# A change to a kernel

A Trainium2 kernel in Tile for eight cores. Each change is traced through the code before it is run; then its result is given, and at the end why.

## The reference

~~~python
import numpy as np
import jax
import jax.numpy as jnp
def _softmax(x, axis=-1):
    return jax.nn.softmax(x, axis=axis)
def _gelu(x):
    return jax.nn.gelu(x, approximate=True)
def _silu(x):
    return jax.nn.silu(x)
def _sigmoid(x):
    return jax.nn.sigmoid(x)
def _layernorm(x, axis=-1, eps=1e-05):
    m = jnp.mean(x, axis=axis, keepdims=True)
    v = jnp.var(x, axis=axis, keepdims=True)
    return (x - m) / jnp.sqrt(v + eps)
def _scatter_add(tgt, idx, src, axis=0):
    return tgt.at[idx].add(src)
def _segment_sum(src, seg, n):
    return jax.ops.segment_sum(src, seg, n)
kernel_name = 'mk_adaln_ffn_d1_seqx_r4_ec64cc'
def setup_float32(seed: int=0):
    np.random.seed(seed)
    _w = jnp.asarray
    def _rec_inputs():
        import jax
        import jax.numpy as jnp
        _rk = jax.random.key(0)
        x = -0.000125 + 0.9999 * jax.random.normal(jax.random.fold_in(_rk, 1), (64, 64, 1024), jnp.float32)
        _lenS = 64 - jax.random.randint(jax.random.fold_in(_rk, 7), (64,), 0, max(1, 64 // 4) + 1, jnp.int32)
        _lenS2 = 64 - jax.random.randint(jax.random.fold_in(_rk, 8), (64,), 0, max(1, 64 // 4) + 1, jnp.int32)
        cond_128 = 0.0061147 + 1.02565 * jax.random.normal(jax.random.fold_in(_rk, 11), (64, 128), jnp.float32)
        fside_S_0 = -0.022604 + 0.987366 * jax.random.normal(jax.random.fold_in(_rk, 12), (64,), jnp.float32)
        return (x, cond_128, fside_S_0)
    x, cond_128, fside_S_0 = _rec_inputs()
    def _L0_cond_setup():
        import jax, jax.numpy as jnp
        import numpy as np
        from jax import lax
        N, C_IN, L = (32, 64, 1024)
        C_OUT, K, GROUPS = (64, 9, 4)
        C_DIM, PAD, STRIDE = (128, 4, 1)
        key = jax.random.key(0)
        k1, k2, k3, k4, k5 = jax.random.split(key, 5)
        x = jax.random.normal(k1, (N, C_IN, L), dtype=jnp.float32)
        c = jax.random.normal(k2, (N, C_DIM), dtype=jnp.float32)
        weight = jax.random.normal(k3, (C_OUT, C_IN // GROUPS, K), dtype=jnp.float32)
        c_weight = jax.random.normal(k4, (C_OUT, C_DIM), dtype=jnp.float32)
        bias = jax.random.normal(k5, (C_OUT,), dtype=jnp.float32)
        return {'x': x, 'c': c, 'weight': weight, 'c_weight': c_weight, 'bias': bias}
    _L0_cond_all = _L0_cond_setup()
    _L0_cond_in = {k: v for k, v in _L0_cond_all.items() if k in ('weight', 'c_weight')}
    del _L0_cond_all
    def _L0_ffn_setup():
        import jax, jax.numpy as jnp
        import numpy as np
        B, S, D = (4, 512, 1024)
        NUM_EXPERTS, TOP_K = (3, 2)
        def _expert_outputs(h, w1, b1, w2, b2):
            pre = jnp.einsum('bsd,edf->ebsf', h, w1) + b1[:, None, None, :]
            act = jnp.stack([jnp.tanh(pre[0]), jax.nn.gelu(pre[1], approximate=False), jax.nn.silu(pre[2])])
            return jnp.einsum('ebsf,efd->ebsd', act, w2) + b2[:, None, None, :]
        key = jax.random.key(0)
        ks = jax.random.split(key, 8)
        scale_in = 1.0 / np.sqrt(D)
        scale_gate = 1.0 / np.sqrt(D + 1)
        return {'h': jax.random.normal(ks[0], (B, S, D), dtype=jnp.float32), 'gate_w': jax.random.uniform(ks[1], (D + 1, NUM_EXPERTS), minval=-scale_gate, maxval=scale_gate, dtype=jnp.float32), 'gate_b': jnp.zeros((NUM_EXPERTS,), dtype=jnp.float32), 'w1': jax.random.uniform(ks[2], (NUM_EXPERTS, D, D), minval=-scale_in, maxval=scale_in, dtype=jnp.float32), 'b1': jnp.zeros((NUM_EXPERTS, D), dtype=jnp.float32), 'w2': jax.random.uniform(ks[3], (NUM_EXPERTS, D, D), minval=-scale_in, maxval=scale_in, dtype=jnp.float32), 'b2': jnp.zeros((NUM_EXPERTS, D), dtype=jnp.float32)}
    _L0_ffn_all = _L0_ffn_setup()
    _L0_ffn_in = {k: v for k, v in _L0_ffn_all.items() if k in ('gate_w', 'gate_b', 'w1', 'b1', 'w2', 'b2')}
    del _L0_ffn_all
    return {'x': x, 'cond_128': cond_128, 'fside_S_0': fside_S_0, 'L0_cond_weight': _L0_cond_in['weight'], 'L0_cond_c_weight': _L0_cond_in['c_weight'], 'L0_ffn_gate_w': _L0_ffn_in['gate_w'], 'L0_ffn_gate_b': _L0_ffn_in['gate_b'], 'L0_ffn_w1': _L0_ffn_in['w1'], 'L0_ffn_b1': _L0_ffn_in['b1'], 'L0_ffn_w2': _L0_ffn_in['w2'], 'L0_ffn_b2': _L0_ffn_in['b2']}
def reference_float32(x, cond_128, fside_S_0, L0_cond_weight, L0_cond_c_weight, L0_ffn_gate_w, L0_ffn_gate_b, L0_ffn_w1, L0_ffn_b1, L0_ffn_w2, L0_ffn_b2):
    import jax
    import jax.numpy as jnp
    def _L0_cond_ref(x, c, weight, c_weight, bias):
        import jax, jax.numpy as jnp
        import numpy as np
        from jax import lax
        N, C_IN, L = (32, 64, 1024)
        C_OUT, K, GROUPS = (64, 9, 4)
        C_DIM, PAD, STRIDE = (128, 4, 1)
        out = lax.conv_general_dilated(x, weight, window_strides=(STRIDE,), padding=[(PAD, PAD)], dimension_numbers=('NCH', 'OIH', 'NCH'), feature_group_count=GROUPS)
        ctx = jnp.einsum('nd,od->no', c, c_weight)
        out = out + ctx[:, :, None] + bias[None, :, None]
        return out
    def _L0_ffn_ref(h, gate_w, gate_b, w1, b1, w2, b2):
        import jax, jax.numpy as jnp
        import numpy as np
        B, S, D = (4, 512, 1024)
        NUM_EXPERTS, TOP_K = (3, 2)
        def _expert_outputs(h, w1, b1, w2, b2):
            pre = jnp.einsum('bsd,edf->ebsf', h, w1) + b1[:, None, None, :]
            act = jnp.stack([jnp.tanh(pre[0]), jax.nn.gelu(pre[1], approximate=False), jax.nn.silu(pre[2])])
            return jnp.einsum('ebsf,efd->ebsd', act, w2) + b2[:, None, None, :]
        b, s, d = h.shape
        vision_len = int(s * 0.3)
        text_strength = jnp.mean(jnp.abs(h[:, vision_len:, :]), axis=(1, 2), keepdims=True)
        vision_strength = jnp.mean(jnp.abs(h[:, :vision_len, :]), axis=(1, 2), keepdims=True)
        modality_ratio = text_strength / (vision_strength + 1e-08)
        modality_ratio = jnp.broadcast_to(modality_ratio, (b, s, 1))
        router_input = jnp.concatenate([h, modality_ratio], axis=-1)
        gate_logits = router_input @ gate_w + gate_b
        gate_scores = jax.nn.softmax(gate_logits, axis=-1)
        top_val, top_idx = jax.lax.top_k(gate_scores, TOP_K)
        top_val = top_val / (jnp.sum(top_val, axis=-1, keepdims=True) + 1e-08)
        expert_out = _expert_outputs(h, w1, b1, w2, b2)
        moe_out = jnp.zeros_like(h)
        batch_idx = jnp.arange(b)
        for i in range(TOP_K):
            j = top_idx[:, 0, i]
            out_i = expert_out[j, batch_idx]
            moe_out = moe_out + top_val[..., i:i + 1] * out_i
        return moe_out
    x = x + _L0_ffn_ref(_L0_cond_ref(x, cond_128, L0_cond_weight, L0_cond_c_weight, fside_S_0), L0_ffn_gate_w, L0_ffn_gate_b, L0_ffn_w1, L0_ffn_b1, L0_ffn_w2, L0_ffn_b2)
    return x
_drawn_inputs = setup_float32
def setup_float32(seed=0):
    import zlib
    import numpy as np
    out = dict(_drawn_inputs(seed))
    spreads = {'L0_ffn_gate_b': (0.0, 0.504), 'L0_ffn_b1': (0.0, 0.798), 'L0_ffn_b2': (0.0, 0.1)}
    factors = {}
    for name, (base, spread) in spreads.items():
        noise = np.random.default_rng([zlib.crc32(name.encode()), seed]).standard_normal(out[name].shape)
        drawn = base * np.exp(spread * noise) if base else spread * noise
        out[name] = jnp.asarray(drawn.astype(out[name].dtype))
    for name, factor in factors.items():
        out[name] = (out[name] * factor).astype(out[name].dtype)
    return out
def setup_inputs():
    return {k: jnp.asarray(v).astype(jnp.bfloat16) for k, v in setup_float32(0).items()}
def reference(**inputs):
    out = reference_float32(**{k: v.astype(jnp.float32) for k, v in inputs.items()})
    return jax.tree.map(lambda v: v.astype(jnp.bfloat16), out)
~~~

## The kernel

This version passes the check below.

~~~python
import ml_dtypes
import numpy as np
from concourse import mybir, bass
from concourse.libnrt import TRN2_NUM_CORES_PER_NODE as NODE, PhysicalAddress, get_dma_mask_from_physical, logical_to_physical_core_id
from concourse.kernels.custom_comms.operand import DstId, remote_transfer
from concourse.kernels.custom_comms.mesh import tile_mesh_allgather_device
I32 = mybir.dt.int32
ET = mybir.EngineType
BF = mybir.dt.bfloat16
F32 = mybir.dt.float32
ALU = mybir.AluOpType
ACT = mybir.ActivationFunctionType
AX = mybir.AxisListType
def input_shard_spec():
    ax = ("core_a", "core_b", "hbm")
    return {"x": (ax, None, None), "cond_128": (ax, None)}
def consts():
    c = np.zeros((128, 192), np.float32)
    c[:, 0:128] = np.eye(128)
    k = c[:, 128:]
    k[:, 0:8] = np.arange(8)
    k[:8, 8:16] = np.triu(np.ones((8, 8)), 1)
    k[:, 16:24] = 1
    k[:, 24:33] = [0, 0, 0, 2, 2, 2, 1, 1, 1]
    k[:8, 33] = np.arange(8)
    k[:, 34] = np.arange(128) % 64
    k[:, 35:38] = np.arange(3)
    k[:, 38:46] = [2, 2, 4, 4, 6, 6, 8, 8]
    k[:, 46:50] = [1, 3, 5, 7]
    k[:, 56] = np.arange(128) // 16 % 2 == 0
    k[:, 57] = np.arange(128) // 16 % 2 == 1
    q = np.arange(128) % 32
    k[:, 58] = (q >= 4) & (q < 8)
    k[:, 59] = (q < 4) * 1.0 - k[:, 58]
    k[:, 60:64] = (q < 8)[:, None] & (q[:, None] % 4 == np.arange(4))
    return c.astype(ml_dtypes.bfloat16)
def cores(arm):
    lg = arm.logical % NODE
    ph = lambda q: logical_to_physical_core_id(q, arm.node_id_4, trn_type="TRN2")
    return lg % 8, ph(lg), lambda r: ph(lg - lg % 8 + r)
def kernel(tc, ins, outs):
    nc = tc.nc
    x, cond, cbias = ins["x"], ins["cond_128"], ins["fside_S_0"]
    cw, ccw = ins["L0_cond_weight"], ins["L0_cond_c_weight"]
    gw, gb = ins["L0_ffn_gate_w"], ins["L0_ffn_gate_b"]
    w1, b1, w2, b2 = ins["L0_ffn_w1"], ins["L0_ffn_b1"], ins["L0_ffn_w2"], ins["L0_ffn_b2"]
    out = outs[0]
    const_d = nc.inline_tensor(consts(), name="const_c")
    V = nc.vector
    OK = "the indices are computed in range"
    def load_regs(ap, eng, hi):
        return nc.values_load_multi_w_load_instructions(ap, engines=[eng], min_val=0, max_val=hi, skip_runtime_bounds_check_because=OK)[1]
    man = tc.manual_schedule()
    man.__enter__()
    with tc.sbuf_pool(name="cst", bufs=1) as cst, tc.sbuf_pool(name="wk", bufs=2) as wk:
        w1p_cm = tc.sbuf_pool(name="w1p", bufs=1)
        w1p = w1p_cm.__enter__()
        wn = cst.tile([64, 16, 9], BF, name="wn")
        nc.sync.dma_start(out=wn[:], in_=cw[:, :, :])
        cb = cst.tile([128, 192], BF, name="cb")
        nc.sync.dma_start(out=cb[:], in_=const_d[:])
        ident = cb[:, 0:128]
        xp = cst.tile([128, 4, 1040], BF, name="xp", tag="xp")
        warm = cst.tile([128, 512], BF, name="warm")
        V.memset(warm[:], 0.0)
        ones = cst.tile([128, 1], F32, name="ones")
        V.memset(ones[:], 1.0)
        V.memset(xp[:, :, 0:4], 0.0)
        V.memset(xp[:, :, 1028:1040], 0.0)
        hush = cst.tile([128, 2], F32, name="hush")
        nc.scalar.activation(hush[:, 0:1], ones[:], ACT.Exp)
        for p in range(4):
            nc.sync.dma_start(out=xp[:, p, 4:1028], in_=x[2 * p:2 * p + 2].rearrange("n c l -> (n c) l"))
        ccn = cst.tile([64, 128], BF, name="ccn")
        nc.gpsimd.dma_start(out=ccn[:], in_=ccw[:, :])
        cn = cst.tile([8, 128], BF, name="cn")
        nc.gpsimd.dma_start(out=cn[:], in_=cond[:, :])
        biasb = cst.tile([1, 64], BF, name="biasb")
        nc.gpsimd.dma_start(out=biasb[:], in_=cbias[:].unsqueeze(0))
        gwm = cst.tile([128, 8, 3], BF, name="gwm")
        nc.gpsimd.dma_start(out=gwm[:], in_=gw[0:1024, :].rearrange("(m s) e -> m s e", s=8))
        gwl = cst.tile([128, 3], BF, name="gwl")
        nc.gpsimd.dma_start(out=gwl[:], in_=gw[1024:1025, :].to_broadcast([128, 3]))
        gbb = cst.tile([128, 3], BF, name="gbb")
        nc.gpsimd.dma_start(out=gbb[:], in_=gb[:].unsqueeze(0).to_broadcast([128, 3]))
        W1 = []
        for hf in range(2):
            W1.append(w1p.tile([128, 3, 8, 512], BF, name=f"w1_{hf}"))
            for e in range(3):
                nc.sync.dma_start(out=W1[hf][:, e], in_=w1[e, :, 512 * hf:512 * hf + 512].rearrange("(m s) f -> m s f", s=8))
            if hf == 0:
                b1b = cst.tile([128, 3, 1024], BF, name="b1b")
                nc.sync.dma_start(out=b1b[:], in_=b1[:, :].unsqueeze(0).to_broadcast([128, 3, 1024]))
        hT = cst.tile([128, 8, 8, 64], BF, name="hT", tag="hT")
        h0lo = cst.tile([128, 8, 8], BF, name="h0lo")
        h0f = cst.tile([128, 8, 8], F32, name="h0f")
        A = cst.tile([128, 8, 2], F32, name="A")
        ctx = cst.tile([128, 64], BF, name="ctx")
        ones1 = cst.tile([1, 128], BF, name="ones1")
        cTr = cst.tile([128, 4, 32], BF, name="cTr")
        sel = cst.tile([128, 4, 128], BF, name="sel", tag="at00")
        wr = cst.tile([128, 9, 64], BF, name="wr")
        hs = cst.tile([128, 8, 8, 64], BF, name="hs")
        info = cst.tile([8, 1], F32, name="info")
        infb = cst.tile([8, 18], BF, name="infb")
        ir = cst.tile([1, 3, 8], I32, name="ir")
        ip = cst.tile([1, 4, 2], I32, name="ip")
        ohx = cst.tile([8, 8, 64], BF, name="ohx")
        with tc.psum_pool(name="pa", bufs=1) as pa:
            T = [pa.tile([128, 2, 512], F32, name=f"T{i}") for i in range(4)]
            wa, wb = T[2], T[3]
            def heat(n):
                for _ in range(n):
                    nc.tensor.matmul(T[1][:, 1, :], warm[:, 0:128], warm[:], start=True, stop=True)
            wm = cst.tile([64, 9, 2, 16], BF, name="wm")
            ck = cst.tile([128, 64], F32, name="ck")
            V.tensor_copy(ck[:], cb[:, 128:192])
            for c in range(2):
                V.tensor_scalar(out=wm[:, :, c, :], in0=wn[:].rearrange("o i k -> o k i"), scalar1=ck[0:64, 56 + c:57 + c], scalar2=None, op0=ALU.mult)
            heat(8)
            V.memset(cTr[:], 0.0)
            V.memset(ones1[:], 1.0)
            B = cst.tile([8, 3], F32, name="B")
            M = cst.tile([8, 3], F32, name="M")
            H = cst.tile([8, 2, 4], F32, name="H")
            Lo = cst.tile([8, 3], F32, name="Lo")
            V.memset(B[:], 0.0)
            V.memset(M[:, 0:1], 6.0)
            V.memset(M[:, 2:3], 7.0)
            V.memset(H[:], 0.0)
            od = cst.tile([8, 2, 3, 8], F32, name="od")
            V.memset(od[:], 0.0)
            V.memset(Lo[:], 0.0)
            V.tensor_copy(infb[:, 17:18], ck[0:8, 33:34])
            V.tensor_copy(sel[:], cb[:, 188:192].unsqueeze(2).to_broadcast([128, 4, 128]))
            nc.tensor.matmul(wb[:, 1, 0:64], ccn[:], ident[0:64, 0:64], start=True, stop=True)
            nc.tensor.matmul(wb[:, 1, 64:72], cn[:], ident[0:8, 0:8], start=True, stop=True)
            for k in range(9):
                for r in range(4):
                    ps = T[2 + k // 5][32 * r:32 * r + 32, 0, 64 * (k % 5):64 * (k % 5) + 64]
                    nc.tensor.matmul(ps, wm[:, 8 - k].rearrange("o c i -> o (c i)"), ident[0:64, 0:64], start=True, stop=True, skip_group_check=True, tile_position=(0, 32 * r))
            heat(4)
            V.tensor_copy(wr[:, 0:5, :], wa[:, 0, 0:320].rearrange("p (k c) -> p k c", c=64))
            nc.scalar.copy(wr[:, 5:9, :], wb[:, 0, 0:256].rearrange("p (k c) -> p k c", c=64))
            cwT = cst.tile([128, 64], BF, name="cwT")
            chi = cst.tile([128, 64], BF, name="chi")
            clo = cst.tile([128, 64], F32, name="clo")
            nc.scalar.copy(cwT[:], wb[:, 1, 0:64])
            for h in range(2):
                nc.scalar.copy(cTr[:, h:4:2, 0:8].rearrange("m i (g p) -> m i g p", g=2), wb[:, 1, 64:72].rearrange("m (p i) -> m i p", i=2).unsqueeze(2).to_broadcast([128, 2, 2, 4]))
            def context():
                cx = wa[:, 1, 0:64]
                nc.tensor.matmul(cx, cTr[:].rearrange("m r j -> m (r j)"), cwT[:], start=True, stop=False)
                nc.tensor.matmul(cx, ones1[:], biasb[:], start=False, stop=True)
                V.tensor_copy(chi[:], cx)
                V.tensor_scalar(out=clo[:], in0=cx, scalar1=ck[:, 58:59], scalar2=None, op0=ALU.mult)
                V.scalar_tensor_tensor(out=ctx[:], in0=chi[:], scalar=ck[:, 59:60], in1=clo[:], op0=ALU.mult, op1=ALU.add)
            for p in range(4):
                ps = T[2 * (p % 2):2 * (p % 2) + 2]
                for u in range(16):
                    if (p, u) == (0, 3):
                        context()
                    s0, s1 = max(0, u - 8), min(7, u)
                    for r in range(4):
                        nc.tensor.matmul(
                            ps[r // 2][:, r % 2, s0 * 32:(s1 + 1) * 32],
                            xp[32 * r:32 * r + 32, p, u:u + 1017:8],
                            wr[32 * r:32 * r + 32, 8 - u + s0:8 - u + s1 + 1, 32 * (r % 2):32 * (r % 2) + 32],
                            start=(u == 0), stop=False, skip_group_check=True)
                for r in range(4):
                    nc.tensor.matmul(ps[r // 2][:, r % 2, 0:256], sel[32 * r:32 * r + 32, p, :], ctx[32 * r:32 * r + 32, 32 * (r % 2):32 * (r % 2) + 32].unsqueeze(1).to_broadcast([32, 8, 32]), start=False, stop=True, skip_group_check=True)
                for n2 in range(2):
                    dst = hT[:, :, 2 * p + n2, :].rearrange("p s (h c) -> p h s c", h=2)
                    pv = ps[n2][:, :, 0:256].rearrange("p h (s c) -> p h s c", c=32)
                    if n2:
                        nc.scalar.copy(dst, pv)
                        nc.scalar.copy(h0f[:, 2 * p + 1, :], ps[1][:, 0, 0:256:32])
                        nc.scalar.copy(h0f[:, 2 * p, :], ps[0][:, 0, 0:256:32])
                    else:
                        V.tensor_copy(dst, pv)
                n = 2 * p
                junk = wk.tile([128, 8, 64], BF, name="junk", tag="t", bufs=3)
                for j, cs in enumerate((slice(0, 19), slice(19, 64))):
                    nc.scalar.activation(junk[:, :, cs], hT[:, :, n, cs], ACT.Abs, accum_out=A[:, n, j:j + 1])
                    V.tensor_reduce(out=A[:, n + 1, j:j + 1], in_=hT[:, :, n + 1, cs], op=ALU.add, axis=AX.XY, apply_absolute_value=True)
                nc.gpsimd.tensor_tensor(out=h0lo[:, n:n + 2, :], in0=h0f[:, n:n + 2, :], in1=hT[:, :, n:n + 2, 0].rearrange("p s n -> p n s"), op=ALU.subtract)
            g0, gs, RC, rows = T[0][0:8, 0, 256:259], T[0][0:8, 1, 256:258], T[1][0:8, 0, 256:262].rearrange("b (k e) -> b k e", k=2), T[1][0:1, 1, 256:280].rearrange("a (k b) -> a k b", k=3)
            for s in range(8):
                nc.tensor.matmul(g0, hT[:, s, :, 0], gwm[:, s, :], start=(s == 0), stop=False, skip_group_check=True)
            for s in range(8):
                nc.tensor.matmul(g0, h0lo[:, :, s], gwm[:, s, :], start=False, stop=(s == 7), skip_group_check=True)
            for j in range(2):
                nc.tensor.matmul(gs[:, j:j + 1], A[:, :, j], ones[:], start=True, stop=True)
            def heat2(n):
                for _ in range(n):
                    nc.tensor.matmul(T[0][:, 1, 0:256], warm[:, 0:128], warm[:, 0:256], start=True, stop=True)
            heat2(6)
            iota, tri, one8 = ck[0:8, 0:8], cb[0:8, 136:144], cb[0:8, 144:152]
            L = cst.tile([8, 3], F32, name="L")
            d = cst.tile([8, 8], F32, name="d")
            V.tensor_tensor(out=L[:], in0=g0, in1=gbb[0:8, :], op=ALU.add)
            V.tensor_scalar(out=d[:, 0:1], in0=gs[:, 0:1], scalar1=1.0 / (19 * 1024), scalar2=1e-8, op0=ALU.mult, op1=ALU.add)
            V.tensor_scalar(out=d[:, 1:2], in0=gs[:, 1:2], scalar1=1.0 / (45 * 1024), scalar2=None, op0=ALU.mult)
            V.tensor_scalar(out=L[:], in0=L[:], scalar1=d[:, 0:1], scalar2=None, op0=ALU.mult)
            V.reciprocal(d[:, 2:3], d[:, 0:1])
            V.scalar_tensor_tensor(out=L[:], in0=gwl[0:8, :], scalar=d[:, 1:2], in1=L[:], op0=ALU.mult, op1=ALU.add)
            V.tensor_tensor(out=info[:, 0:1], in0=d[:, 1:2], in1=d[:, 2:3], op=ALU.mult)
            Q = cst.tile([8, 3, 2], F32, name="Q")
            L0 = L[:, 0:1].to_broadcast([8, 2])
            V.tensor_tensor(out=Q[:, 0, :], in0=L0, in1=L[:, 1:3], op=ALU.is_ge)
            V.tensor_tensor(out=Q[:, 1:3, 0], in0=L0, in1=L[:, 1:3], op=ALU.is_lt)
            V.tensor_tensor(out=Q[:, 1, 1:2], in0=L[:, 1:2], in1=L[:, 2:3], op=ALU.is_ge)
            V.tensor_tensor(out=Q[:, 2, 1:2], in0=L[:, 1:2], in1=L[:, 2:3], op=ALU.is_lt)
            W = cst.tile([8, 3], F32, name="W")
            V.tensor_tensor(out=W[:], in0=Q[:, :, 0], in1=Q[:, :, 1], op=ALU.add)
            V.tensor_tensor(out=infb[:, 1:10].rearrange("b (k e) -> b k e", k=3), in0=W[:].unsqueeze(1).to_broadcast([8, 3, 3]),
                            in1=ck[0:8, 24:33].rearrange("b (k e) -> b k e", k=3), op=ALU.is_equal)
            X = infb[:, 1:4]
            nc.tensor.matmul(RC[:, 1, :], one8, X, start=True, stop=True)
            nc.tensor.matmul(RC[:, 0, :], tri, X, start=True, stop=True)
            heat2(10)
            V.tensor_copy(Lo[:, 1:2], X[:, 0:1])
            V.tensor_scalar(out=Lo[:, 0:1], in0=X[:, 0:1], scalar1=-1.0, scalar2=1.0, op0=ALU.mult, op1=ALU.add)
            lf = cst.tile([8, 3], F32, name="lf")
            lx = cst.tile([8, 3], F32, name="lx")
            t0 = cst.tile([8, 3], F32, name="t0")
            t1 = cst.tile([8, 3], F32, name="t1")
            V.tensor_tensor(out=od[:, 0], in0=RC[:, 1, :].unsqueeze(2).to_broadcast([8, 3, 8]), in1=ck[0:8, 38:46].unsqueeze(1).to_broadcast([8, 3, 8]), op=ALU.is_ge)
            V.tensor_tensor(out=od[:, 1, :, 0:4], in0=RC[:, 1, :].unsqueeze(2).to_broadcast([8, 3, 4]), in1=ck[0:8, 46:50].unsqueeze(1).to_broadcast([8, 3, 4]), op=ALU.is_equal)
            V.tensor_reduce(out=H[:, :, 1:4], in_=od[:], op=ALU.add, axis=AX.X)
            V.tensor_tensor(out=lf[:], in0=RC[:, 0, :], in1=H[:, 0, 1:4], op=ALU.is_equal)
            V.tensor_tensor(out=B[:, 1:3], in0=H[:, 0, 0:2], in1=H[:, 0, 1:3], op=ALU.add)
            V.tensor_scalar(out=M[:, 1:2], in0=H[:, 1, 1:2], scalar1=6.0, scalar2=None, op0=ALU.add)
            V.tensor_tensor(out=lx[:], in0=X, in1=lf[:], op=ALU.mult)
            V.tensor_tensor(out=t0[:], in0=RC[:, 0, :], in1=B[:], op=ALU.add)
            V.tensor_tensor(out=lf[:], in0=lf[:], in1=M[:], op=ALU.mult)
            V.scalar_tensor_tensor(out=t1[:], in0=H[:, 1, 1:4], scalar=1.0, in1=Lo[:], op0=ALU.subtract, op1=ALU.add)
            V.tensor_reduce(out=d[:, 3:4], in_=lx[:], op=ALU.add, axis=AX.X)
            V.tensor_tensor(out=t0[:], in0=t0[:], in1=lf[:], op=ALU.max)
            V.tensor_scalar(out=t1[:], in0=t1[:], scalar1=-1.0, scalar2=None, op0=ALU.mult)
            V.tensor_tensor(out=t0[:], in0=t0[:], in1=X, op=ALU.mult)
            S = infb[:, 10:16].rearrange("b (k e) -> b k e", k=2)
            V.scalar_tensor_tensor(out=S[:, 0, :], in0=t1[:], scalar=d[:, 3:4], in1=Lo[:], op0=ALU.mult, op1=ALU.add)
            V.tensor_reduce(out=d[:, 4:5], in_=t0[:], op=ALU.add, axis=AX.X)
            V.tensor_tensor(out=t1[:], in0=X, in1=S[:, 0, :], op=ALU.add)
            oh = cst.tile([8, 2, 8], BF, name="oh")
            V.tensor_scalar(out=oh[:, 0, :], in0=iota, scalar1=d[:, 4:5], scalar2=None, op0=ALU.is_equal)
            V.tensor_scalar(out=oh[:, 1, :], in0=iota, scalar1=d[:, 4:5], scalar2=2.0, op0=ALU.is_equal, op1=ALU.mult)
            V.tensor_scalar(out=S[:, 1, :], in0=t1[:], scalar1=-1.0, scalar2=1.0, op0=ALU.mult, op1=ALU.add)
            nc.tensor.matmul(rows[:, 0, :], infb[:, 17:18], oh[:, 0, :], start=True, stop=True)
            for k in range(2):
                for e in range(1, 3):
                    nc.tensor.matmul(rows[:, 1 + k, :], S[:, k, e:e + 1], oh[:, e - 1, :], start=(e == 1), stop=(e == 2))
            heat2(6)
            V.tensor_copy(ip[:], rows[:, 1:3, 0:8:2].rearrange("a k p -> a p k"))
            V.tensor_copy(ir[:], rows)
            rn = load_regs(ir[0:1, 0, :], ET.DVE, 7)
            for q in range(8):
                V.tensor_copy(hs[:, :, q, :], hT[:, :, bass.ds(rn[q], 1), :].rearrange("m s n c -> m s (n c)"))
            pk = ip[:].rearrange("a p k -> a (p k)")
            re = load_regs(pk[:, 0:2], ET.PE, 2) + load_regs(pk[:, 2:8], ET.PE, 2)
            rd = load_regs(pk, ET.DVE, 2)
            rs = load_regs(ir[0:1, 0, :], ET.SP, 7)
            sa, sb = load_regs(ir[0:1, 2, 6:8], ET.SP, 2)
            V.tensor_copy(infb[:, 0:1], info[:])
            V.tensor_tensor(out=infb[:, 16:17], in0=info[:, 0:1], in1=infb[:, 0:1], op=ALU.subtract)
            V.tensor_copy(ohx[:], oh[:, 0, :].unsqueeze(2).to_broadcast([8, 8, 64]))
        lhs = lambda p, s: hs[:, s, 2 * p:2 * p + 2, :].rearrange("m n c -> m (n c)")
        one = lambda ap: ap.rearrange("m a f -> m (a f)")
        b1m = cst.tile([128, 1024], BF, name="b1m")
        for h, r in ((0, sa), (1, sb)):
            nc.sync.dma_start(out=b1m[64 * h:64 * h + 64, :], in_=b1[bass.ds(r, 1), :].to_broadcast([64, 1024]))
        w1x = []
        def load_w1x(hf):
            w1x.append(w1p.tile([128, 8, 512], BF, name=f"w1x{hf}", tag="w1x"))
            nc.sync.dma_start(out=w1x[hf][:], in_=w1[bass.ds(sb, 1), :, 512 * hf:512 * hf + 512].rearrange("a (m s) f -> m (a s) f", s=8))
        load_w1x(0)
        W2 = []
        def load_w2(dh):
            W2.append(cst.tile([128, 3, 8, 512], BF, name=f"w2_{dh}"))
            for e in range(3):
                nc.sync.dma_start(out=W2[dh][:, e], in_=w2[e, :, 512 * dh:512 * dh + 512].rearrange("(j p) d -> p j d", p=128))
        load_w2(0)
        load_w2(1)
        xr, w2x = [], []
        b2b = cst.tile([128, 3, 1024], BF, name="b2b")
        def load_rest():
            nc.sync.dma_start(out=b2b[:], in_=b2[:, :].unsqueeze(0).to_broadcast([128, 3, 1024]))
            for p in range(4):
                xr.append(wk.tile([128, 1024], BF, name="xr", bufs=4))
                for h in range(2):
                    nc.sync.dma_start(out=xr[p][64 * h:64 * h + 64, :], in_=x[bass.ds(rs[2 * p + h], 1)].rearrange("n c l -> (n c) l"))
            for dh, (tag, w) in enumerate((("hT", 512), ("xp", 520))):
                w2x.append(cst.tile([128, 8, w], BF, name=f"w2x{dh}", tag=tag))
                nc.sync.dma_start(out=w2x[dh][:, :, 0:512], in_=w2[bass.ds(sb, 1), :, 512 * dh:512 * dh + 512].rearrange("a (j p) d -> p (a j) d", p=128))
        K = cst.tile([128, 4, 3], F32, name="K")
        C = cst.tile([128, 4, 2, 3], F32, name="C")
        C2 = cst.tile([128, 4, 2], F32, name="C2")
        ti = cst.tile([128, 4, 18], F32, name="ti")
        rowf = cst.tile([128, 4], F32, name="rowf")
        def gates_mm(pz):
            gt = pz.tile([128, 4, 32], F32, name="gt", bufs=1)
            for p in range(4):
                oc = ohx[:, 2 * p:2 * p + 2, :].rearrange("b i c -> b (i c)")
                nc.tensor.matmul(gt[:, p, 0:18], oc, infb[:], start=True, stop=True)
                for s in range(8):
                    nc.tensor.matmul(gt[:, p, 20:23], lhs(p, s), gwm[:, s, :], start=(s == 0), stop=(s == 7))
            return gt
        lg = cst.tile([128, 4, 3], F32, name="lg")
        t3 = cst.tile([128, 4, 3], F32, name="t3")
        mx = cst.tile([128, 4, 1], F32, name="mx")
        E = cst.tile([128, 4, 3], F32, name="E")
        bc3 = lambda a: a.to_broadcast([128, 4, 3])
        def gates_1(gt):
            V.tensor_copy(ti[:], gt[:, :, 0:18])
            V.tensor_tensor(out=lg[:], in0=gt[:, :, 20:23], in1=gbb[:].unsqueeze(1).to_broadcast([128, 4, 3]), op=ALU.add)
            V.scalar_tensor_tensor(out=rowf[:], in0=gt[:, :, 17], scalar=64.0, in1=ck[:, 34:35].to_broadcast([128, 4]), op0=ALU.mult, op1=ALU.add)
            V.tensor_tensor(out=ti[:, :, 0:1], in0=ti[:, :, 0:1], in1=ti[:, :, 16:17], op=ALU.add)
            V.tensor_tensor(out=t3[:], in0=gwl[:].unsqueeze(1).to_broadcast([128, 4, 3]), in1=bc3(ti[:, :, 0:1]), op=ALU.mult)
            V.tensor_tensor(out=lg[:], in0=lg[:], in1=t3[:], op=ALU.add)
            V.tensor_reduce(out=mx[:], in_=lg[:], op=ALU.max, axis=AX.X)
            V.tensor_tensor(out=lg[:], in0=lg[:], in1=bc3(mx[:]), op=ALU.subtract)
            nc.scalar.activation(E[:], lg[:], ACT.Exp)
            nc.scalar.activation(hush[:, 1:2], ones[:], ACT.Tanh)
        def gates_2():
            sc = cst.tile([128, 4, 8], F32, name="sc")
            c = lambda i: sc[:, :, i:i + 1]
            e = lambda i: E[:, :, i:i + 1]
            V.tensor_tensor(out=c(1), in0=e(0), in1=e(1), op=ALU.max)
            V.tensor_tensor(out=c(0), in0=e(0), in1=e(1), op=ALU.min)
            V.tensor_reduce(out=c(3), in_=E[:], op=ALU.add, axis=AX.X)
            V.tensor_tensor(out=c(2), in0=c(1), in1=e(2), op=ALU.min)
            V.tensor_tensor(out=c(4), in0=c(1), in1=e(2), op=ALU.max)
            V.reciprocal(c(3), c(3))
            V.tensor_tensor(out=c(5), in0=c(0), in1=c(2), op=ALU.max)
            V.tensor_tensor(out=sc[:, :, 4:6], in0=sc[:, :, 4:6], in1=c(3).to_broadcast([128, 4, 2]), op=ALU.mult)
            V.scalar_tensor_tensor(out=c(6), in0=c(4), scalar=1e-8, in1=c(5), op0=ALU.add, op1=ALU.add)
            V.reciprocal(c(6), c(6))
            V.tensor_tensor(out=sc[:, :, 4:6], in0=sc[:, :, 4:6], in1=c(6).to_broadcast([128, 4, 2]), op=ALU.mult)
            V.tensor_tensor(out=K[:], in0=ti[:, :, 4:7], in1=bc3(c(4)), op=ALU.mult)
            V.tensor_tensor(out=t3[:], in0=ti[:, :, 7:10], in1=bc3(c(5)), op=ALU.mult)
            V.tensor_tensor(out=K[:], in0=K[:], in1=t3[:], op=ALU.add)
            V.tensor_tensor(out=C[:], in0=ti[:, :, 10:16].rearrange("t p (k e) -> t p k e", k=2), in1=K[:].unsqueeze(2).to_broadcast([128, 4, 2, 3]), op=ALU.mult)
            V.tensor_scalar(out=C2[:], in0=C[:, :, :, 2], scalar1=0.5, scalar2=None, op0=ALU.mult)
        every = cst.tile([128, 8, 4], F32, name="every")
        rowi = cst.tile([128, 8, 4], I32, name="rowi")
        rowj = cst.tile([128, 2, 8], I32, name="rowj")
        rowl = cst.tile([128, 3, 4], I32, name="rowl")
        def share_rows():
            tile_mesh_allgather_device(tc, every[:], rowf[:], "R p f -> S p R f", replica_groups=[list(range(8))])
        def row_index():
            for r in range(8):
                V.tensor_scalar(out=rowi[:, r, :], in0=every[:, r, :], scalar1=512.0 * r, scalar2=None, op0=ALU.add)
            V.tensor_copy(rowl[:], rowi[:, 5:8, :])
            for dh in range(2):
                V.tensor_scalar(out=rowj[:, dh], in0=rowi[:, :, 3], scalar1=2.0, scalar2=float(dh), op0=ALU.mult, op1=ALU.add)
        actT = {(p, k): cst.tile([128, 8, 128], BF, name=f"at{p}{k}", tag=f"at{p}{k}") for p in range(4) for k in range(2)}
        units = [(hf, p, k) for hf in range(2) for p in range(4) for k in range(2)]
        zt, at = {}, {}
        pz_cm = tc.psum_pool(name="pz", bufs=2)
        pz = pz_cm.__enter__()
        def l1_mm(u):
            hf, p, k = u
            z = zt[u] = pz.tile([128, 512], F32, name="z", bufs=3)
            for s in range(8):
                st = dict(start=(s == 0), stop=(s == 7))
                if (p, k) == (3, 1):
                    st["skip_group_check"] = True
                    nc.tensor.matmul(z[0:64, :], hs[:, s, 6, :], one(W1[hf][:, bass.ds(re[7], 1), s, :]), **st)
                    nc.tensor.matmul(z[64:128, :], hs[:, s, 7, :], w1x[hf][:, s, :], **st)
                else:
                    nc.tensor.matmul(z[:], lhs(p, s), one(W1[hf][:, bass.ds(re[2 * p + k], 1), s, :]), **st)
        zbs = {}
        def l1_bias(u):
            hf, p, k = u
            f = slice(512 * hf, 512 * hf + 512)
            zb = zbs[u] = wk.tile([128, 512], F32, name="zb", tag="zb", bufs=4)
            bias = b1m[:, f] if (p, k) == (3, 1) else one(b1b[:, bass.ds(rd[2 * p + k], 1), f])
            V.tensor_tensor(out=zb[:], in0=zt[u][:], in1=bias, op=ALU.add)
        def l1_act(u):
            hf, p, k = u
            zb = zbs[u]
            use = {0: (0, 1), 1: (1, 2)}[k] if p < 3 else (0, 1, 2)
            a = None
            for n, e in enumerate(use):
                t = wk.tile([128, 512], BF, name="t", tag="t", bufs=3)
                c = C[:, p, k, e:e + 1]
                last = n == len(use) - 1
                o = lambda: wk.tile([128, 512], BF, name="af", bufs=LAG + 2) if last else wk.tile([128, 512], BF, name="a", bufs=2)
                if e == 2:
                    c2 = C2[:, p, k:k + 1]
                    nc.scalar.activation(t[:], zb[:], ACT.Tanh, scale=0.5)
                    V.tensor_scalar(out=t[:], in0=t[:], scalar1=c2, scalar2=c2, op0=ALU.mult, op1=ALU.add)
                    V.tensor_tensor(out=t[:], in0=t[:], in1=zb[:], op=ALU.mult)
                    b = o()
                    V.tensor_tensor(out=b[:], in0=t[:], in1=a[:], op=ALU.add)
                else:
                    nc.scalar.activation(t[:], zb[:], ACT.Tanh if e == 0 else ACT.Gelu)
                    b = o()
                    if n:
                        V.scalar_tensor_tensor(out=b[:], in0=t[:], scalar=c, in1=a[:], op0=ALU.mult, op1=ALU.add)
                    else:
                        V.tensor_scalar(out=b[:], in0=t[:], scalar1=c, scalar2=None, op0=ALU.mult)
                a = b
            at[u] = a
        def l1_tr(u):
            hf, p, k = u
            tp = pz.tile([128, 4, 128], BF, name="tp")
            for j in range(4):
                nc.tensor.transpose(tp[:, j, :], at[u][:, 128 * j:128 * j + 128], ident[:])
            nc.scalar.copy(actT[p, k][:, 4 * hf:4 * hf + 4, :], tp[:])
        xbs = {}
        def xbias(p, exs=(0, 1, 2)):
            if 0 in exs:
                xbs[p] = wk.tile([128, 1024], F32, name="xb")
            xb = xbs[p]
            for ex in exs:
                V.scalar_tensor_tensor(out=xb[:], in0=b2b[:, ex], scalar=K[:, p, ex:ex + 1], in1=xr[p][:] if ex == 0 else xb[:], op0=ALU.mult, op1=ALU.add)
        LAG = 4
        for i, u in enumerate(units):
            l1_mm(u)
            if i == 0:
                gt = gates_mm(pz)
                l1_bias(u)
                gates_1(gt)
                share_rows()
            elif i == 1:
                l1_bias(u)
                gates_2()
                l1_act(units[0])
            else:
                l1_bias(u)
                l1_act(units[i - 1])
                if i >= 13:
                    xbias(0, (i - 13,))
            if i == 7:
                load_w1x(1)
                load_rest()
            if i >= LAG:
                l1_tr(units[i - LAG])
        l1_act(units[-1])
        row_index()
        w1p_cm.__exit__(None, None, None)
        man.__exit__(None, None, None)
        man = tc.manual_schedule(engines={ET.PE, ET.DVE, ET.Activation, ET.Pool})
        man.__enter__()
        rows = out[:, :, :].rearrange("n c l -> (n c) l")
        halves = rows.rearrange("b (h l) -> (b h) l", h=2)
        with tc.sbuf_pool(name="rvp", bufs=1) as rvp:
            rv = [[rvp.tile([128, 1024], BF, name=f"rv{p}_{r}") for r in range(1, 8)] for p in range(4)]
            with tc.collective(replica_groups=[list(range(8))], shared_outs=[t[:] for l in rv for t in l], sems=5) as cc:
                def send(p, dh, ob):
                    sl = slice(512 * dh, 512 * dh + 512)
                    sem = cc.sems[p if p < 3 else 3 + dh]
                    for arm in tc.SwitchCoreId([ET.Pool, ET.SP] if p == 3 or dh else [ET.Pool], n=4 * NODE):
                        r, ps, of = cores(arm)
                        if r:
                            pa = PhysicalAddress.from_phys(of(0))
                            cc.remote_dma_fused([remote_transfer(dst_ids=[DstId(rid=pa.rid, pnc=pa.pnc)], dma_engine_mask=get_dma_mask_from_physical(ps, of(0)),
                                                                 remote_sem=sem.sem, src=ob[:, sl], dst=rv[p][r - 1][:, sl])])
                            continue
                        total = sum(bin(get_dma_mask_from_physical(of(q), ps)).count("1") for q in range(1, 8))
                        if (p, dh) == (0, 0):
                            cc.wait_entry_barrier(synchronizes=[ob[:, sl]])
                        if p < 3 and not dh:
                            continue
                        w = sl if p == 3 else slice(0, 1024)
                        view, index = (halves, lambda q: rowj[:, dh, q:q + 1]) if p == 3 else (rows, lambda q: rowi[:, q, p:p + 1])
                        scatter(view, index(0), ob[:, w])
                        cc.wait_inc(sem, total if p == 3 else 2 * total, acquire=[t[:, w] for t in rv[p]])
                        for q in range(1, 5):
                            scatter(view, index(q), rv[p][q - 1][:, w])
                        for q in range(5, 8):
                            for h in range(2):
                                mark(nc.sync.dma_start(out=rows[bass.ds(rr[h][(q - 5) * 4 + p], 64), w], in_=rv[p][q - 1][64 * h:64 * h + 64, w]))
                def scatter(view, index, data):
                    mark(nc.gpsimd.indirect_dma_start(view, bass.IndirectOffsetOnAxis(ap=index, axis=0), data, None))
                def mark(w):
                    tc.add_to_no_dep_group("rows", w.ins)
                    tc.declare_no_dep(w.ins, group="rows", reason="each rank, position and half writes rows of its own")
                rr = [load_regs(rowl[64 * h:64 * h + 1, :, :].rearrange("a q p -> a (q p)"), ET.SP, 4096 - 64) for h in range(2)]
                late = list(units[-LAG:])
                for p in range(4):
                    xb = xbs[p]
                    ob = wk.tile([128, 1024], BF, name="ob")
                    for dh in range(2):
                        sl = slice(512 * dh, 512 * dh + 512)
                        o = pz.tile([128, 512], F32, name="o")
                        for j in range(8):
                            nc.tensor.matmul(o[:], actT[p, 0][:, j, :], one(W2[dh][:, bass.ds(re[2 * p], 1), j, :]), start=(j == 0), stop=False, skip_group_check=True)
                        for j in range(8):
                            st = dict(start=False, stop=(j == 7), skip_group_check=True)
                            if p < 3:
                                nc.tensor.matmul(o[:], actT[p, 1][:, j, :], one(W2[dh][:, bass.ds(re[2 * p + 1], 1), j, :]), **st)
                            else:
                                nc.tensor.matmul(o[0:64, :], actT[p, 1][:, j, 0:64], one(W2[dh][:, bass.ds(re[7], 1), j, :]), **st)
                                nc.tensor.matmul(o[64:128, :], actT[p, 1][:, j, 64:128], w2x[dh][:, j, 0:512], **st)
                        if late:
                            l1_tr(late.pop(0))
                        V.tensor_tensor(out=ob[:, sl], in0=o[:], in1=xb[:, sl], op=ALU.add)
                        send(p, dh, ob)
                    if p < 3:
                        xbias(p + 1)
        pz_cm.__exit__(None, None, None)
    man.__exit__(None, None, None)
~~~

## The check

Each version is built for the chip and then run in the instruction-level simulator with its race detector on. The run must end, and the outputs must be finite and agree with the reference within bounds. A version can fail by a data race, a semaphore race, a deadlock, NaN or inf, wrong values, a read of memory that it has not written, or a refusal by the build. The simulator fills memory that was never written with NaN and refuses most reads of bytes that still belong to an earlier tile. Tile gives a tile its slot at its first write; tiles of one tag take their slots in the order in which the code first writes them, while other ready work may be reordered; a deadlock over slots is found when the kernel is built.

## Change 1, to the kernel above

~~~diff
--- before.py
+++ after.py
@@ -24,7 +24,7 @@
     k[:, 24:33] = [0, 0, 0, 2, 2, 2, 1, 1, 1]
     k[:8, 33] = np.arange(8)
     k[:, 34] = np.arange(128) % 64
-    k[:, 35:38] = np.arange(3)
+    k[:3, 40:43] = np.eye(3)
     k[:, 38:46] = [2, 2, 4, 4, 6, 6, 8, 8]
     k[:, 46:50] = [1, 3, 5, 7]
     k[:, 56] = np.arange(128) // 16 % 2 == 0
@@ -194,7 +194,9 @@
             def heat2(n):
                 for _ in range(n):
                     nc.tensor.matmul(T[0][:, 1, 0:256], warm[:, 0:128], warm[:, 0:256], start=True, stop=True)
-            heat2(6)
+            logT = T[2][0:3, 0, :]
+            for s in range(8):
+                nc.tensor.matmul(logT, gwm[:, s, :], hT[:, s, :, :].rearrange("m n c -> m (n c)"), start=(s == 0), stop=(s == 7), skip_group_check=True)
             iota, tri, one8 = ck[0:8, 0:8], cb[0:8, 136:144], cb[0:8, 144:152]
             L = cst.tile([8, 3], F32, name="L")
             d = cst.tile([8, 8], F32, name="d")
@@ -218,7 +220,7 @@
             X = infb[:, 1:4]
             nc.tensor.matmul(RC[:, 1, :], one8, X, start=True, stop=True)
             nc.tensor.matmul(RC[:, 0, :], tri, X, start=True, stop=True)
-            heat2(10)
+            heat2(17)
             V.tensor_copy(Lo[:, 1:2], X[:, 0:1])
             V.tensor_scalar(out=Lo[:, 0:1], in0=X[:, 0:1], scalar1=-1.0, scalar2=1.0, op0=ALU.mult, op1=ALU.add)
             lf = cst.tile([8, 3], F32, name="lf")
@@ -251,14 +253,19 @@
             for k in range(2):
                 for e in range(1, 3):
                     nc.tensor.matmul(rows[:, 1 + k, :], S[:, k, e:e + 1], oh[:, e - 1, :], start=(e == 1), stop=(e == 2))
-            heat2(6)
+            heat2(10)
             V.tensor_copy(ip[:], rows[:, 1:3, 0:8:2].rearrange("a k p -> a p k"))
             V.tensor_copy(ir[:], rows)
-            rn = load_regs(ir[0:1, 0, :], ET.DVE, 7)
+            rn = []
             for q in range(8):
+                if q in (0, 2):
+                    rn += load_regs(ir[0:1, 0, q:(8 if q else 2)], ET.DVE, 7)
                 V.tensor_copy(hs[:, :, q, :], hT[:, :, bass.ds(rn[q], 1), :].rearrange("m s n c -> m s (n c)"))
+            lgs = wk.tile([3, 8, 64], F32, name="lgs", tag="zb", bufs=4)
+            for q in range(8):
+                V.tensor_copy(lgs[:, q, :].unsqueeze(1), logT.rearrange("e (n c) -> e n c", n=8)[:, bass.ds(rn[q], 1), :])
             pk = ip[:].rearrange("a p k -> a (p k)")
-            re = load_regs(pk[:, 0:2], ET.PE, 2) + load_regs(pk[:, 2:8], ET.PE, 2)
+            re = load_regs(pk[:, 0:2], ET.PE, 2)
             rd = load_regs(pk, ET.DVE, 2)
             rs = load_regs(ir[0:1, 0, :], ET.SP, 7)
             sa, sb = load_regs(ir[0:1, 2, 6:8], ET.SP, 2)
@@ -303,8 +310,7 @@
             for p in range(4):
                 oc = ohx[:, 2 * p:2 * p + 2, :].rearrange("b i c -> b (i c)")
                 nc.tensor.matmul(gt[:, p, 0:18], oc, infb[:], start=True, stop=True)
-                for s in range(8):
-                    nc.tensor.matmul(gt[:, p, 20:23], lhs(p, s), gwm[:, s, :], start=(s == 0), stop=(s == 7))
+                nc.tensor.matmul(gt[:, p, 20:23], lgs[:, 2 * p:2 * p + 2, :].rearrange("e i c -> e (i c)"), ck[0:3, 40:43], start=True, stop=True)
             return gt
         lg = cst.tile([128, 4, 3], F32, name="lg")
         t3 = cst.tile([128, 4, 3], F32, name="t3")
@@ -419,6 +425,8 @@
         LAG = 4
         for i, u in enumerate(units):
             l1_mm(u)
+            if i == 1:
+                re += load_regs(pk[:, 2:8], ET.PE, 2)
             if i == 0:
                 gt = gates_mm(pz)
                 l1_bias(u)
~~~

### Trace

1. The hunks, in order.
 - `consts()`: `k[:, 35:38] = np.arange(3)` goes; `k[:3, 40:43] = np.eye(3)` stands in its place.
 - `heat2(6)` goes; eight matmuls write `logT = T[2][0:3, 0, :]`, reading `gwm` and `hT`.
 - `heat2(10)` becomes `heat2(17)`, and the later `heat2(6)` becomes `heat2(10)`; both write T[0][:, 1, 0:256].
 - `rn` is loaded in two pieces; a new tile `lgs` [3, 8, 64] F32 under tag "zb" in `wk` takes eight DVE copies from `logT`.
 - `re` gets only `pk[:, 0:2]` at first.
 - `gates_mm`: eight matmuls into `gt[:, p, 20:23]` become one, with `lgs` stationary and `ck[0:3, 40:43]` moving.
 - Main loop: at i == 1 `re` is extended with `pk[:, 2:8]`.

2. Constants. Columns 35 to 37 are dropped; does anything read them? The reads of `ck` are 0:8, 24:33, 33:34, 34:35, 38:46, 46:50, 56:58, 58:59 and 59:60; `cb` is read directly at 0:128, 136:152 and 188:192, where 188:192 is k columns 60:64. None touches 35:38. That removal is harmless.

3. The new columns are 40, 41 and 42 on rows 0 to 2. What do they hold when `consts()` returns? The statement after the new one is `k[:, 38:46] = [2, 2, 4, 4, 6, 6, 8, 8]`, over all rows. By column: 38→2, 39→2, 40→4, 41→4, 42→6, 43→6, 44→8, 45→8. It runs after the identity is written and covers columns 40:43 on every row. No later assignment (46:50, 56, 57, 58, 59, 60:64) restores them. So k[0:3, 40:43] is [[4,4,6],[4,4,6],[4,4,6]], not an identity. `V.tensor_copy(ck[:], cb[:, 128:192])` carries those values over exactly, as 4 and 6 are exact in bf16. The old user, `ck[0:8, 38:46]` in the `od` comparison, still sees 2,2,4,4,6,6,8,8, so routing is unharmed.

4. `logT`. Stationary `gwm[:, s, :]` is [128, 3] and moving `hT[:, s]` is 512 contiguous bf16 columns; the output is 3 partitions by 512 fp32, one bank exactly. The Trainium skill's PSUM page caps a matmul output at one bank, so it fits. Bank T[2][:, 0] last held the conv output of p = 3, n2 = 0 (for odd p, `ps = T[2:4]`). Its readers are the `V.tensor_copy(dst, pv)` and the `h0f` copy; the new matmuls read all eight n of `hT`, and Tile adds the waits for both the data and the bank reuse. `start=(s == 0)` begins the sum; no other group is open there. Does another writer touch it before the copies? Both remaining `heat2` calls write T[0] and the route matmuls write T[0] and T[1], so no. `logT`[e, n*64+c] is the logit of expert e for row (n, c).

5. More `heat2` trips. They write T[0][:, 1, 0:256] with start=True. `gs` lies in the same bank at columns 256:258, but its groups are complete, and clearing has-written bits leaves data alone. `gs` is read by DVE before the X that the second call's neighbours depend on. No new bank enters.

6. `rn`. At q = 0, `ir[0:1, 0, 0:2]` gives two registers; at q = 2, `ir[0:1, 0, 2:8]` gives six, appended. Trips: q = 1 uses rn[1], q = 2 uses rn[2] after the load, q = 7 uses rn[7]. Length is 8. `ir` is written before either load.

7. `lgs`. Each copy writes [3, 1, 64] from `logT` viewed [3, 8, 64] with a dynamic n in 0..7; DVE may read PSUM and writes SBUF fp32. All eight q are written, so all 512 columns of three partitions are filled before `gates_mm`. Slots: [3, 8, 64] F32 is 2048 bytes per partition, equal to `zb`. Is a slot deadlock possible over four bufs? `lgs` takes slot 0, zb of units 0, 1 and 2 take slots 1, 2 and 3, and unit 3 needs slot 0. The last reader of `lgs` is `gates_mm` at i = 0, queued on PE well before unit 3's matmuls. Unit 4 needs unit 0's slot, released by `l1_act(units[0])` at i = 1. It closes.

8. `re`. At i = 0, unit (0,0,0) uses re[0]; at i = 1, (0,0,1) uses re[1]; then the six are appended; at i = 2, (0,1,0) uses re[2]. `re[7]` is first needed at i = 7. `re +=` extends the same list in place, which `l1_mm` sees. `ip` sits in `cst` with its own tag, unmodified after its copy. This is sound.

9. The new gate matmul. Operands: `lgs` slices [3, 128] fp32 and `ck[0:3, 40:43]` [3, 3] fp32, both in SBUF at partition 0, output [128, 3] in PSUM. Types match and the shapes fit; `A` with `ones` is already an fp32 pair of this kind. The preceding group in columns 0:18 is complete when its start clears bits. Legal.

10. The value of that matmul. For row t with logits l0, l1, l2 it gives sum over e of l_e times row e. With the matrix of step 3 the result is (4S, 4S, 6S), where S = l0 + l1 + l2. The reference needs (l0, l1, l2). `gates_1` then adds `gbb` and the ratio term, subtracts the maximum, and takes Exp; all exponents are at most 0 and the sum is at least 1, so nothing becomes NaN or inf.

11. Does the error survive the bounds? `gates_2` takes only the largest and second softmax values, c(4) and c(5), normalised. The conv output sums 144 products of unit-variance values, standard deviation about 12, and the context about 11, so h is about 16. Gate weights are uniform within 1/32, about 0.018; over 1024 terms logits have standard deviation near 9. With (4S, 4S, 6S): S well above 0 gives about (1, 0); S well below 0 gives a near-tie between experts 0 and 1, parted only by bias and ratio terms common to all rows of a batch entry. The true split depends on the gap of the two largest logits. So for about half the rows the weights of the two expert outputs go from values near (1, 0) to a split set by bias alone. Expert outputs are of order one or more in these scales (pre-activation about 9, gelu of that through w2), so the errors are comparable with the output itself.

12. Weighing. Slots, PSUM banks, register loads and operand legality close in steps 4 to 9. The identity is overwritten in `consts()` on every run, so gate logits are wrong with certainty and stay finite. The forecast is wrong values at the output comparison, with no earlier stop.

Verdict before the run: it gives wrong values (chance of passing: 2 in 100).

### Result

The version gave wrong values.

~~~text
AssertionError: relative error 4.528085e-01 > 2e-2
assert 0.45280850652907517 < 0.02
~~~

## Trying a fix

Steps 3 and 10 found it: the gate matmul reads 4s and 6s where `np.eye(3)` should stand, hence the relative error 4.528085e-01 over 2e-2. Routing needs columns 38:46 as they are, so the identity moves to 35:38, free by step 2, at its write and its read.

~~~diff
--- before.py
+++ after.py
@@ -25,5 +25,5 @@
     k[:8, 33] = np.arange(8)
     k[:, 34] = np.arange(128) % 64
-    k[:3, 40:43] = np.eye(3)
+    k[:3, 35:38] = np.eye(3)
     k[:, 38:46] = [2, 2, 4, 4, 6, 6, 8, 8]
     k[:, 46:50] = [1, 3, 5, 7]
@@ -311,5 +311,5 @@
                 oc = ohx[:, 2 * p:2 * p + 2, :].rearrange("b i c -> b (i c)")
                 nc.tensor.matmul(gt[:, p, 0:18], oc, infb[:], start=True, stop=True)
-                nc.tensor.matmul(gt[:, p, 20:23], lgs[:, 2 * p:2 * p + 2, :].rearrange("e i c -> e (i c)"), ck[0:3, 40:43], start=True, stop=True)
+                nc.tensor.matmul(gt[:, p, 20:23], lgs[:, 2 * p:2 * p + 2, :].rearrange("e i c -> e (i c)"), ck[0:3, 35:38], start=True, stop=True)
             return gt
         lg = cst.tile([128, 4, 3], F32, name="lg")
~~~

No later assignment in `consts()` touches columns 35:38, and 0 and 1 are exact in bf16, so each row of `lgs` comes back transposed as its three logits. Shapes, tiles, slots and waits stay as they were in a run that reached the comparison. The remaining risk is a second value error hidden behind the first, such as in the dynamic copies out of `logT`; their indices recount correctly, so a pass is expected. Chance of passing: 95 in 100.

The patched version passed the check.

The pass confirms that the misplaced identity was the fault within the check's bounds and that no second one was hidden behind it; the patched version was not run on a chip. The try's phrase "each row of `lgs` comes back transposed as its three logits" is wrong: a row of `lgs` holds one expert's logits, and it is each column, one per row of `hs`, that comes back as three logits. The patch cures the fault and gives up nothing of the change. Its two hunks belong together, and neither was run alone. Columns 50:56, which no assignment in `consts()` writes, would have served as well.

## Why change 1 failed

The deciding rule is from the code: the later of two overlapping array assignments wins. Before the change no line read such an identity, since the gate matmuls took `gwm` directly. Expert selection comes from `g0`, so the experts were right and only their weights wrong.

On a chip the same constants would be loaded, so its result would be wrong too; not run.

The trace in hindsight. Step 3 decided it, and step 10 carried it to (4S, 4S, 6S); the result stayed finite, as step 10 argued. Step 11 says the rows' split is "set by bias alone", where its own earlier words give "bias and ratio terms": the tie between columns 0 and 1 keeps the ratio term through `gwl`, so "alone" is false. Its size estimates were not tested by the run beyond the single figure. The patched version keeps the `lgs`, `re` and `heat2` lines, so the closings of steps 4 to 9 hold in the simulator.

To carry over. When a change puts a new constant into a shared table, list the columns of every assignment in their order of execution, and check that none after the new one changes any part of it, and that the new one changes no entry that another line still needs.
